# Reordering the TensorE blocks of the pipelined attention and routing iteration, with a swap of two waits in the GpSimd dispatch

A Trainium2 kernel in raw Bass, reviewed for correctness before it was run.

## The reference

~~~python
import numpy as np
import jax
import jax.numpy as jnp
def _softmax(x, axis=-1):
    return jax.nn.softmax(x, axis=axis)
def _gelu(x):
    return jax.nn.gelu(x, approximate=True)
def _silu(x):
    return jax.nn.silu(x)
def _sigmoid(x):
    return jax.nn.sigmoid(x)
def _layernorm(x, axis=-1, eps=1e-05):
    m = jnp.mean(x, axis=axis, keepdims=True)
    v = jnp.var(x, axis=axis, keepdims=True)
    return (x - m) / jnp.sqrt(v + eps)
def _scatter_add(tgt, idx, src, axis=0):
    return tgt.at[idx].add(src)
def _segment_sum(src, seg, n):
    return jax.ops.segment_sum(src, seg, n)
kernel_name = 'mk_early_fusion_d1_tok_img768_r4_755968'
def setup_inputs(seed: int=0):
    np.random.seed(seed)
    _w = jnp.asarray
    def _rec_inputs():
        import jax
        import jax.numpy as jnp
        _rk = jax.random.key(seed)
        x = -0.000222058 + 0.999998 * jax.random.normal(jax.random.fold_in(_rk, 1), (32, 64, 64, 3), jnp.float32)
        txt = -0.00015822 + 0.554492 * jax.random.normal(jax.random.fold_in(_rk, 2), (32, 32, 192), jnp.float32)
        return (x, txt)
    x, txt = _rec_inputs()
    def _L0_tok_setup():
        import jax, jax.numpy as jnp
        import numpy as np
        PATCH = 16
        def _extract_patches(x, p):
            B, H, W, C = x.shape
            x = x.reshape(B, H // p, p, W // p, p, C)
            x = x.transpose(0, 1, 3, 2, 4, 5)
            return x.reshape(B, H // p * (W // p), p * p * C)
        key = jax.random.key(seed)
        k1, k2, k3 = jax.random.split(key, 3)
        B, H, W, C = (128, 64, 64, 3)
        patch_dim = PATCH * PATCH * C
        hidden = 192
        n_patches = H // PATCH * (W // PATCH)
        x = jax.random.normal(k1, (B, H, W, C), dtype=jnp.float32)
        Wp = jax.random.normal(k2, (patch_dim, hidden), dtype=jnp.float32) * 0.02
        b = jnp.zeros((hidden,), dtype=jnp.float32)
        pos_emb = jax.random.normal(k3, (n_patches, hidden), dtype=jnp.float32) * 0.02
        return {'x': x, 'W': Wp, 'b': b, 'pos_emb': pos_emb}
    _L0_tok_all = _L0_tok_setup()
    _L0_tok_in = {k: v for k, v in _L0_tok_all.items() if k in ('W', 'b', 'pos_emb')}
    del _L0_tok_all
    def _L0_attn_setup():
        import jax, jax.numpy as jnp
        import numpy as np
        ROPE_THETA = 10000.0
        def rope(x):
            B, S, D = x.shape
            half = D // 2
            inv_freq = 1.0 / ROPE_THETA ** (jnp.arange(half, dtype=jnp.float32) * 2.0 / D)
            ang = jnp.arange(S, dtype=jnp.float32)[:, None] * inv_freq[None, :]
            cos, sin = (jnp.cos(ang), jnp.sin(ang))
            x1, x2 = (x[..., 0::2], x[..., 1::2])
            r1 = x1 * cos - x2 * sin
            r2 = x1 * sin + x2 * cos
            return jnp.stack([r1, r2], axis=-1).reshape(B, S, D)
        key = jax.random.key(seed)
        ks = jax.random.split(key, 9)
        B, S, D = (4, 512, 192)
        w = 0.02
        return {'X': jax.random.normal(ks[0], (B, S, D), dtype=jnp.float32), 'Wq': jax.random.normal(ks[1], (D, D), dtype=jnp.float32) * w, 'bq': jnp.zeros((D,), dtype=jnp.float32), 'Wk': jax.random.normal(ks[2], (D, D), dtype=jnp.float32) * w, 'bk': jnp.zeros((D,), dtype=jnp.float32), 'Wv': jax.random.normal(ks[3], (D, D), dtype=jnp.float32) * w, 'bv': jnp.zeros((D,), dtype=jnp.float32), 'Wo': jax.random.normal(ks[4], (D, D), dtype=jnp.float32) * w, 'bo': jnp.zeros((D,), dtype=jnp.float32)}
    _L0_attn_all = _L0_attn_setup()
    _L0_attn_in = {k: v for k, v in _L0_attn_all.items() if k in ('Wq', 'bq', 'Wk', 'bk', 'Wv', 'bv', 'Wo', 'bo')}
    del _L0_attn_all
    def _L0_ffn_setup():
        import jax, jax.numpy as jnp
        import numpy as np
        import math
        B, S, D = (4, 1024, 192)
        E = 8
        TOP_K = 2
        H = 512
        CAP_F = 1.25
        EPS = 1e-06
        ALPHA = 1.0
        key = jax.random.key(seed)
        k0, k1, k2, k3 = jax.random.split(key, 4)
        x = jax.random.normal(k0, (B, S, D), jnp.float32)
        gate_w = jax.random.normal(k1, (E, D), jnp.float32) * 0.02
        w13 = jax.random.normal(k2, (E, 2 * H, D), jnp.float32) * 0.02
        w2 = jax.random.normal(k3, (E, D, H), jnp.float32) * 0.02
        norm_w = jnp.ones((E, D), jnp.float32)
        return {'x': x, 'gate_w': gate_w, 'w13': w13, 'w2': w2, 'norm_w': norm_w}
    _L0_ffn_all = _L0_ffn_setup()
    _L0_ffn_in = {k: v for k, v in _L0_ffn_all.items() if k in ('gate_w', 'w13', 'w2', 'norm_w')}
    del _L0_ffn_all
    return {'x': x, 'txt': txt, 'L0_tok_W': _L0_tok_in['W'], 'L0_tok_b': _L0_tok_in['b'], 'L0_tok_pos_emb': _L0_tok_in['pos_emb'], 'L0_attn_Wq': _L0_attn_in['Wq'], 'L0_attn_bq': _L0_attn_in['bq'], 'L0_attn_Wk': _L0_attn_in['Wk'], 'L0_attn_bk': _L0_attn_in['bk'], 'L0_attn_Wv': _L0_attn_in['Wv'], 'L0_attn_bv': _L0_attn_in['bv'], 'L0_attn_Wo': _L0_attn_in['Wo'], 'L0_attn_bo': _L0_attn_in['bo'], 'L0_ffn_gate_w': _L0_ffn_in['gate_w'], 'L0_ffn_w13': _L0_ffn_in['w13'], 'L0_ffn_w2': _L0_ffn_in['w2'], 'L0_ffn_norm_w': _L0_ffn_in['norm_w']}
def reference(x, txt, L0_tok_W, L0_tok_b, L0_tok_pos_emb, L0_attn_Wq, L0_attn_bq, L0_attn_Wk, L0_attn_bk, L0_attn_Wv, L0_attn_bv, L0_attn_Wo, L0_attn_bo, L0_ffn_gate_w, L0_ffn_w13, L0_ffn_w2, L0_ffn_norm_w):
    import jax
    import jax.numpy as jnp
    def _L0_tok_ref(x, W, b, pos_emb):
        import jax, jax.numpy as jnp
        import numpy as np
        PATCH = 16
        def _extract_patches(x, p):
            B, H, W, C = x.shape
            x = x.reshape(B, H // p, p, W // p, p, C)
            x = x.transpose(0, 1, 3, 2, 4, 5)
            return x.reshape(B, H // p * (W // p), p * p * C)
        patches = _extract_patches(x, PATCH)
        proj = jnp.einsum('bnd,dh->bnh', patches, W) + b
        return proj + pos_emb[None, :, :]
    def _L0_attn_ref(X, Wq, bq, Wk, bk, Wv, bv, Wo, bo):
        import jax, jax.numpy as jnp
        import numpy as np
        ROPE_THETA = 10000.0
        def rope(x):
            B, S, D = x.shape
            half = D // 2
            inv_freq = 1.0 / ROPE_THETA ** (jnp.arange(half, dtype=jnp.float32) * 2.0 / D)
            ang = jnp.arange(S, dtype=jnp.float32)[:, None] * inv_freq[None, :]
            cos, sin = (jnp.cos(ang), jnp.sin(ang))
            x1, x2 = (x[..., 0::2], x[..., 1::2])
            r1 = x1 * cos - x2 * sin
            r2 = x1 * sin + x2 * cos
            return jnp.stack([r1, r2], axis=-1).reshape(B, S, D)
        NUM_HEADS = 12
        B, S, D = X.shape
        hd = D // NUM_HEADS
        q = rope(X @ Wq + bq)
        k = rope(X @ Wk + bk)
        v = X @ Wv + bv
        qh = q.reshape(B, S, NUM_HEADS, hd)
        kh = k.reshape(B, S, NUM_HEADS, hd)
        vh = v.reshape(B, S, NUM_HEADS, hd)
        scores = jnp.einsum('bqhd,bkhd->bhqk', qh, kh) / jnp.sqrt(jnp.float32(hd))
        causal = jnp.tril(jnp.ones((S, S), dtype=bool))
        scores = jnp.where(causal[None, None, :, :], scores, -jnp.inf)
        weights = jax.nn.softmax(scores, axis=-1)
        out = jnp.einsum('bhqk,bkhd->bqhd', weights, vh).reshape(B, S, D)
        return out @ Wo + bo
    def _L0_ffn_ref(x, gate_w, w13, w2, norm_w):
        import jax, jax.numpy as jnp
        import numpy as np
        import math
        B, S, D = (4, 1024, 192)
        E = 8
        TOP_K = 2
        H = 512
        CAP_F = 1.25
        EPS = 1e-06
        ALPHA = 1.0
        Bx, Sx, Dx = x.shape
        N = Bx * Sx
        cap = int(math.ceil(CAP_F * TOP_K * N / E))
        xf = x.reshape(N, Dx)
        logits = xf.astype(jnp.float32) @ gate_w.T
        probs = jax.nn.softmax(logits, axis=-1)
        top_p, top_i = jax.lax.top_k(probs, TOP_K)
        w = top_p / jnp.sum(top_p, axis=-1, keepdims=True)
        flat_e = top_i.reshape(-1)
        onehot = jax.nn.one_hot(flat_e, E, dtype=jnp.int32)
        pos = jnp.take_along_axis(jnp.cumsum(onehot, axis=0) - 1, flat_e[:, None], axis=1)[:, 0]
        keep = pos < cap
        didx = flat_e * cap + jnp.minimum(pos, cap - 1)
        safe = jnp.where(keep, didx, E * cap)
        x_rep = jnp.repeat(xf, TOP_K, axis=0)
        buf = jnp.zeros((E * cap + 1, Dx), x.dtype).at[safe].set(x_rep)
        buf = buf[:-1].reshape(E, cap, Dx)
        z = 2.0 * buf
        z = z * jax.lax.rsqrt(jnp.mean(z * z, axis=-1, keepdims=True) + EPS)
        z = z * norm_w[:, None, :]
        gu = jnp.einsum('ecd,ehd->ech', z, w13)
        g, u = jnp.split(gu, 2, axis=-1)
        y = buf + ALPHA * jnp.einsum('ech,edh->ecd', jax.nn.silu(g) * u, w2)
        y_tok = y.reshape(E * cap, Dx)[didx]
        cw = (w.reshape(-1) * keep.astype(w.dtype)).astype(x.dtype)
        out = (cw[:, None] * y_tok).reshape(N, TOP_K, Dx).sum(axis=1)
        return out.reshape(Bx, Sx, Dx)
    h = _L0_tok_ref(x, L0_tok_W, L0_tok_b, L0_tok_pos_emb)
    h = jnp.concatenate([h, txt], axis=1)
    h = h + _L0_attn_ref(_layernorm(h, axis=-1), L0_attn_Wq, L0_attn_bq, L0_attn_Wk, L0_attn_bk, L0_attn_Wv, L0_attn_bv, L0_attn_Wo, L0_attn_bo)
    h = h + _L0_ffn_ref(_layernorm(h, axis=-1), L0_ffn_gate_w, L0_ffn_w13, L0_ffn_w2, L0_ffn_norm_w)
    return h
_drawn_inputs = setup_inputs
def setup_inputs(seed=0):
    import zlib
    import numpy as np
    out = dict(_drawn_inputs(seed))
    spreads = {'L0_tok_b': (0.0, 0.1),
     'L0_attn_bq': (0.0, 0.8),
     'L0_attn_bk': (0.0, 0.8),
     'L0_attn_bv': (0.0, 0.1),
     'L0_attn_bo': (0.0, 0.1),
     'L0_ffn_norm_w': (1.0, 0.6)}
    factors = {'L0_attn_Wq': 8.0, 'L0_attn_Wk': 8.0, 'L0_ffn_w13': 6.339, 'L0_ffn_w2': 6.264}
    for name, (base, spread) in spreads.items():
        noise = np.random.default_rng([zlib.crc32(name.encode()), seed]).standard_normal(out[name].shape)
        drawn = base * np.exp(spread * noise) if base else spread * noise
        out[name] = jnp.asarray(drawn.astype(out[name].dtype))
    for name, factor in factors.items():
        out[name] = (out[name] * factor).astype(out[name].dtype)
    return out
~~~

## The kernel before

This version passed the check below.

Parts that the change does not touch are left out, as marked.

~~~python
from contextlib import ExitStack
import numpy as np
import concourse.bass as bass
from concourse import mybir
F32 = mybir.dt.float32
BF16 = mybir.dt.bfloat16
U32 = mybir.dt.uint32
ALU = mybir.AluOpType
ACT = mybir.ActivationFunctionType
AX = mybir.AxisListType
P = 128
B, IMG, PATCH, CH = 32, 64, 16, 3
NPATCH = (IMG // PATCH) ** 2
PDIM = PATCH * PATCH * CH
PK = PDIM // P
NTXT = 32
S = NPATCH + NTXT
D = 192
D0, D1 = P, D - P
HEADS, HD = 12, 16
HG = HEADS // 4
NT = B // 2
HALF = 64
N = B * S
E, H = 8, 512
MH = H // P
CAP = -(-5 * 2 * N // (4 * E))
CC, CR = 4, CAP // 4
ROW = D + E + 2
W_COL, ID_COL, RMS_COL = D, D + E, D + E + 1
SPP = E * CAP // P
FAR = 1.0e5
LN_EPS, RMS_EPS = 1e-5, 1e-6
assert CAP == 480 and N == 1536
def shape_constants():
# ... lines 36 to 51 left out
    c["mask"] = np.tile(mask, (1, HEADS))
    live = np.zeros(P, bool)
    live[:S] = live[HALF:HALF + S] = True
    experts = np.tile(np.arange(E, dtype=np.float32), (P, 1))
# ... lines 56 to 73 left out
SMALL = SPARE0 + SPP
PEEL = 6
STEPS = {"B": 1, "C": 1, "R1": 3, "R2": 8}
def build(nc, patches, txt, posb, tokb, tokw, wqkv, wo, gate, w13, w2, normw,
          rope, mask, small, order, ident, out):
    slots = nc.dram_tensor("slots", (E * CAP, ROW), F32, kind="Internal").ap()
    fused = nc.dram_tensor("patch_tokens", (B * NPATCH, D), F32, kind="Internal").ap()
    with ExitStack() as ctx:
        def sb(name, shape, dt=F32):
            return ctx.enter_context(nc.sbuf_tensor(name, shape, dt))
        def sem(name):
            return ctx.enter_context(nc.semaphore(name))
# ... lines 86 to 152 left out
        w13a_sb = sb("w13a_sb", [P, 2, 2 * H])
        w13b_sb = sb("w13b_sb", [D1, 2, 2 * H])
        w2_sb = sb("w2_sb", [P, 2, MH, D])
        nw0_sb = sb("nw0_sb", [P, E])
        nw1_sb = sb("nw1_sb", [D1, E])
        zs = sb("zs", [CR, 2, CC, ROW])
        zn = sb("zn", [CR, CC, D])
        z0 = sb("z0", [P, 2, CAP])
        z1 = sb("z1", [D1, 2, CAP])
        sg = sb("sg", [P, 2, CAP])
        hT = sb("hT", [P, MH, CAP])
# ... lines 164 to 166 left out
        bank = [ctx.enter_context(nc.psum_tensor(f"bank{i}", [P, 512], F32)) for i in range(8)]
# ... lines 168 to 174 left out
        s_pre = sem("vector_pre_step")
        s_xn = sem("xn_ready"); s_xt = sem("xn_turned"); s_xT = sem("xT_ready")
        s_qkv = sem("qkv_product"); s_rope = sem("rope_parts"); s_qk = sem("qk_ready")
        s_v = sem("v_ready"); s_qkt = sem("qk_turned"); s_qkT = sem("qkT_ready")
        sA = sem("vector_step_A")
        s_sc = sem("scores"); s_sh = sem("scores_shifted"); s_exp = sem("exp_ready")
# ... lines 181 to 183 left out
        s_oT = sem("oT_ready"); s_proj = sem("projection"); s_var2 = sem("variance2_ready")
        s_rstd2 = sem("rstd2_ready"); s_x2 = sem("x2_ready"); sC = sem("vector_step_C")
        s_res = sem("residual_added"); s_st2 = sem("statistics2"); s_mv2 = sem("mean_variance2")
        s_x2t = sem("x2_turned"); s_x2T = sem("x2T_ready"); s_ssq = sem("square_sum")
        s_ms = sem("mean_square"); s_rms = sem("rms_ready"); s_gate = sem("logits")
        s_lg = sem("logits_copied"); s_top = sem("logits_sorted"); s_choice = sem("choice_ready")
        s_chosen = sem("chosen_ready"); s_diff = sem("logit_gap"); s_ratio = sem("ratio_ready")
        s_hots = sem("hots_ready"); s_pos = sem("positions"); s_slot = sem("slot_ready")
        s_disp = sem("dispatched"); sR1 = sem("vector_step_R1")
        sR2 = sem("vector_step_R2"); s_rowx = sem("row_x_ready")
        s_w = [sem("expert_weights_even"), sem("expert_weights_odd")]; s_nw = sem("norm_w_in")
        s_zs = [sem("slots_in_even"), sem("slots_in_odd")]
# ... lines 196 to 200 left out
        def pipeline(eng, iteration):
            def stages(i):
                return ([0 <= i - k < NT for k in range(5)]
                        + [i % 2 == 1 and 5 <= i <= NT + 3, i % 2 == 0 and 6 <= i <= NT + 4])
            for i in range(PEEL):
                iteration(i, i // 2, i, i % 4, *stages(i))
# ... lines 207 to 212 left out
        def _(sp):
# ... lines 214 to 217 left out
            sp.dma_start(tokb_sb[:, :], tokb).then_inc(s_posb, 16)
            sp.dma_start(ident_sb[:, :], ident).then_inc(s_const, 16)
            sp.wait_ge(s_gaps, 1)
            tx = txt.rearrange("(t two) s d -> two s t d", two=2)
            for two in range(2):
                at = two * HALF + NPATCH
                sp.dma_start(h_all[at:at + NTXT, :, :], tx[two]).then_inc(s_txt, 16)
            sp.dma_start(rope_sb[:, :, :], rope.rearrange("p (a b) -> p a b", a=2)).then_inc(s_const, 16)
            sp.dma_start(mask_sb[:, :, :], mask.rearrange("p (a b) -> p a b", a=HEADS)).then_inc(s_const, 16)
            sp.dma_start(small_sb[:, :], small).then_inc(s_const, 16)
            sp.dma_start(orderf_sb[:, :], order).then_inc(s_const, 16)
            sp.dma_start(wqkv0_sb[:, :], wqkv[0:P, :]).then_inc(s_wqkv, 16)
            sp.dma_start(wqkv1_sb[:, :], wqkv[P:D + 1, :]).then_inc(s_wqkv, 16)
            sp.dma_start(wo0_sb[:, :], wo[0:P, :]).then_inc(s_wo, 16)
            sp.dma_start(wo1_sb[:, :], wo[P:D + 1, :]).then_inc(s_wo, 16)
            sp.dma_start(gate_sb[:, 0, :], gate[0:P, :]).then_inc(s_wo, 16)
            sp.dma_start(gate_sb[0:D1, 1, :], gate[P:D, :]).then_inc(s_wo, 16)
            sp.wait_ge(s_ptok, 4)
            sp.dma_start(fused.rearrange("(g p) d -> p g d", p=P), ptok_sb[:, :, :]).then_inc(s_ptok_out, 16)
            sp.wait_ge(s_ptok_out, 16)
            fu = fused.rearrange("(t two s) d -> two s t d", two=2, s=NPATCH)
            for two in range(2):
                sp.dma_start(h_all[two * HALF:two * HALF + NPATCH, :, :], fu[two]).then_inc(s_ptok_in, 16)
            sp.wait_ge(s_zero, 1)
            sp.dma_start(slots.rearrange("(p r) c -> p r c", p=P), zero_sb[:, :, :]).then_inc(s_slots0, 16)
# ... lines 243 to 246 left out
            def load_weights(e, par):
                sp.dma_start(w13a_sb[:, par, :], w13[bass.ds(e * D, P), :]).then_inc(s_w[par], 16)
                sp.dma_start(w13b_sb[:, par, :], w13[bass.ds(e * D + P, D1), :]).then_inc(s_w[par], 16)
                sp.dma_start(w2_sb[:, par, :, :],
                             w2[bass.ds(e * H, H), :].rearrange("(m p) d -> p m d", p=P)).then_inc(s_w[par], 16)
# ... lines 252 to 255 left out
            load_weights(1, 1)
            sp.wait_ge(s_x2, NT)
            ho = out[0:N, :].rearrange("(b s) d -> b s d", s=S).rearrange("(t two) s d -> two s t d", two=2)
            for two in range(2):
                sp.dma_start(ho[two], h_all[two * HALF:two * HALF + S, :, :]).then_inc(s_h_out, 16)
            sp.wait_ge(s_disp, 32 * NT)
            load_slots(0, 0)
            load_slots(1, 1)
            with sp.Fori(1, E // 2) as pair:
                for par in range(2):
                    e = pair * 2
                    sp.wait_ge(s_down, 2 * (e + (par - 1)))
                    load_weights(e + par, par)
                    sp.wait_ge(s_yw, CC * (e + (par - 1)))
                    sp.wait_ge(s_tok, e + (par - 1))
                    load_slots(e + par, par)
        @block.tensor
        def _(pe):
            pe.wait_ge(s_tokw, 16)
            pe.wait_ge(s_patch, 32)
            for g in range(4):
                for k in range(PK):
                    mm = pe.matmul(bank[g][:, 0:D], patch_sb[:, k, g * P:(g + 1) * P], tokw_sb[:, k, :],
                                   start=(k == 0), stop=(k == PK - 1))
                mm.then_inc(s_pe_tok, 1)
            pe.wait_ge(s_const, 16 * 5)
            pe.wait_ge(s_wqkv, 32)
            pe.wait_ge(s_wo, 64)
            pe.wait_ge(s_ones, 1)
            pe.wait_ge(s_ptok, 4)
            def iteration(i, half, i0, quad, a, b, c, d, m, r1, r2):
                par = quad % 2
                if a:
                    pe.wait_ge(s_xn, i + 1)
                    if i0 >= 1:
                        pe.wait_ge(s_rope, i)
                    pe.transpose(bank[4][:, 0:P], xn[:, 0:D0], ident_sb[:, :])
                    pe.transpose(bank[4][0:D1, P:2 * P], xn[:, D0:D], ident_sb[:, :]).then_inc(s_xt, 1)
                if b:
                    pe.wait_ge(s_qkT, 2 * i)
                    if i0 >= 2:
                        pe.wait_ge(s_pT, 2 * (i - 1))
                    q = 1 - par
                    for j in range(4):
                        for g in range(HG):
                            for lo in (0, HALF):
                                mm = pe.matmul(bank[j][lo:lo + HALF, g * S:(g + 1) * S],
                                               qkT[32 * j:32 * j + HD, q, 0, g, lo:lo + HALF],
                                               qkT[32 * j:32 * j + HD, q, 1, g, lo:lo + S],
                                               start=True, stop=True)
                    mm.then_inc(s_sc, 1)
                if a:
                    pe.wait_ge(s_xT, i + 1)
                    x0 = xT0[:, :, :, :].rearrange("p a b c -> p (a b c)")
                    x1 = xT1[:, :, :, :].rearrange("p a b c -> p (a b c)")
                    pe.matmul(bank[4][:, 0:2 * D], x0[:, HALF:3 * HALF], wqkv0_sb[:, 0:2 * D], start=True, stop=False)
                    pe.matmul(bank[4][:, 0:2 * D], x1[:, HALF:3 * HALF], wqkv1_sb[:, 0:2 * D], start=False, stop=True)
                    if i0 >= 1:
                        pe.wait_ge(s_v, 4 * i)
                    for two in range(2):
                        o = bank[5][:, two * D:(two + 1) * D]
                        pe.matmul(o, x0[:, two * P:(two + 1) * P], wqkv0_sb[:, 2 * D:3 * D], start=True, stop=False)
                        mm = pe.matmul(o, x1[:, two * P:(two + 1) * P], wqkv1_sb[:, 2 * D:3 * D], start=False, stop=True)
                    mm.then_inc(s_qkv, 1)
                if c:
                    pe.wait_ge(s_pT, 2 * (i - 1))
                    pe.wait_ge(s_v, 4 * (i - 1))
                    if i0 >= 3:
                        pe.wait_ge(s_res, i - 2)
                    for p in range(HEADS // 2):
                        for two in range(2):
                            lo = two * HALF
                            w = 2 * (HD + 1)
                            mm = pe.matmul(bank[6][lo:lo + HALF, p * w:(p + 1) * w],
                                           pT[:, par, p, lo:lo + HALF],
                                           vbd[:, par, two, p, :, :].rearrange("p a b -> p (a b)"),
                                           start=True, stop=True)
                    mm.then_inc(s_pv, 1)
                if b:
                    pe.wait_ge(s_exp, i)
                    for p in range(HEADS // 2):
                        mm = pe.transpose(bank[p // 3][:, (p % 3) * P:(p % 3 + 1) * P],
                                          pr[:, 2 * p:2 * p + 2, :].rearrange("p a b -> p (a b)"), ident_sb[:, :])
                        if p % 3 == 2:
                            mm.then_inc(s_pt, 1)
                if r1:
                    pe.wait_ge(s_hots, half - 1)
                    pe.wait_ge(s_lg, i - 3)
                    p0 = 2 * P
                    pe.matmul(bank[7][:, p0:p0 + E], order_sb[:, 0:P], hots[:, 0, :], start=True, stop=True)
                    pe.matmul(bank[7][:, p0 + E:p0 + 2 * E], order_sb[:, 0:P], hots[:, 1, :], start=True, stop=False)
                    pe.matmul(bank[7][:, p0 + E:p0 + 2 * E], order_sb[:, P:2 * P], hots[:, 0, :], start=False, stop=True)
                    pe.matmul(bank[7][:, p0 + 2 * E:p0 + 3 * E], order_sb[:, P:2 * P], hots[:, 0, :], start=True, stop=False)
                    pe.matmul(bank[7][:, p0 + 2 * E:p0 + 3 * E], order_sb[:, P:2 * P], hots[:, 1, :],
                              start=False, stop=True).then_inc(s_pos, 1)
                if d:
                    pe.wait_ge(s_x2, i - 2)
                    if i0 >= 4:
                        pe.wait_ge(s_lg, i - 3)
                    if i0 >= 6 and not par:
                        pe.wait_ge(sR2, STEPS["R2"] * (half - 3) + 2)
                    pe.transpose(bank[7][:, 0:P], x2[:, 1 - par, 0:D0], ident_sb[:, :])
                    pe.transpose(bank[7][0:D1, P:2 * P], x2[:, 1 - par, D0:D], ident_sb[:, :]).then_inc(s_x2t, 1)
                if c:
                    pe.wait_ge(s_att, i - 1)
                    pe.transpose(bank[6][:, 0:P], att[:, 0:D0], ident_sb[:, :])
                    pe.transpose(bank[6][0:D1, P:2 * P], att[:, D0:D], ident_sb[:, :]).then_inc(s_ot, 1)
                if a:
                    pe.wait_ge(s_qk, i + 1)
                    if b:
                        pe.wait_ge(s_scread, i)
                    for r in range(2):
                        for g in range(HG):
                            mm = pe.transpose(bank[2 + r][:, g * P:(g + 1) * P],
                                              qk[:, r, 4 * g:4 * g + 4, :].rearrange("p a b -> p (a b)"), ident_sb[:, :])
                        mm.then_inc(s_qkt, 1)
                if d:
                    pe.wait_ge(s_x2T, i - 2)
                    pe.matmul(bank[7][:, 0:E], x2T0[:, :], gate_sb[:, 0, :], start=True, stop=False)
                    pe.matmul(bank[7][:, 0:E], x2T1[:, :], gate_sb[0:D1, 1, :], start=False, stop=True).then_inc(s_gate, 1)
                if c:
                    pe.wait_ge(s_oT, i - 1)
                    pe.matmul(bank[6][:, 0:D], oT0[:, :], wo0_sb[:, :], start=True, stop=False)
                    pe.matmul(bank[6][:, 0:D], oT1[:, :], wo1_sb[:, :], start=False, stop=True).then_inc(s_proj, 1)
            pipeline(pe, iteration)
            def turn(e, par):
                pe.wait_ge(s_zn, CC * (e + 1))
                for c in range(CC):
                    pe.transpose(bank[4][:, c * CR:(c + 1) * CR], zn[:, c, 0:D0], ident_sb[0:CR, 0:CR])
                    mm = pe.transpose(bank[5][0:D1, c * CR:(c + 1) * CR], zn[:, c, D0:D], ident_sb[0:CR, 0:CR])
                mm.then_inc(s_zt, 1)
            def expert(e, e0, par, more):
                pe.wait_ge(s_w[par], 24 * (e - par) + 48)
                pe.wait_ge(s_z, 2 * (e + 1))
                for m in range(MH):
                    q = 2 * (m % 2)
                    if e0 >= 1 or m >= 2:
                        pe.wait_ge(s_hT, MH * e + m - 1)
                    for r in range(2):
                        cols = slice(r * H + m * P, r * H + (m + 1) * P)
                        pe.matmul(bank[q + r][:, 0:CAP], w13a_sb[:, par, cols], z0[:, par, :], start=True, stop=False)
                        mm = pe.matmul(bank[q + r][:, 0:CAP], w13b_sb[:, par, cols], z1[:, par, :], start=False, stop=True)
                    mm.then_inc(s_up, 1)
                if more:
                    turn(e + 1, 1 - par)
                pe.wait_ge(s_hT, MH * (e + 1))
                for c in range(CC):
                    if c % 2 == 0 and e0 >= 1:
                        pe.wait_ge(s_yx, 2 * e + (c // 2 - 1))
                    for m in range(MH):
                        mm = pe.matmul(bank[6 + c // 2][0:CR, (c % 2) * D:(c % 2 + 1) * D],
                                       hT[:, m, c * CR:(c + 1) * CR], w2_sb[:, par, m, :],
                                       start=(m == 0), stop=(m == MH - 1))
                    if c % 2 == 1:
                        mm.then_inc(s_down, 1)
            turn(0, 0)
            expert(0, 0, 0, True)
# ... lines 413 to 416 left out
            expert(E - 2, E - 2, 0, True)
            expert(E - 1, E - 1, 1, False)
        @block.scalar
        def _(act):
            act.wait_ge(s_ones, 1)
            def iteration(i, half, i0, quad, a, b, c, d, m, r1, r2):
                par = quad % 2
                if a:
                    act.wait_ge(s_xt, i + 1)
                    if i0 >= 1:
                        act.wait_ge(s_qkv, i)
                    for n, xT, at in ((P, xT0, 0), (D1, xT1, P)):
                        turned = bank[4][0:n, at:at + P].rearrange("p (a c) -> p a c", a=2)
                        ins = act.copy(xT[0:n, :, :, :], turned.unsqueeze(2).to_broadcast([n, 2, 2, HALF]))
                    ins.then_inc(s_xT, 1)
                if d:
                    act.wait_ge(s_x2, i - 2)
                    if i0 >= 5:
                        act.wait_ge(s_ms, i - 4)
                    act.activation(squares[:, :], x2[:, 1 - par, :], ACT.Square, scale=D ** -0.5,
                                   accum_out=ssq[:, 1 - par:2 - par]).then_inc(s_ssq, 1)
                    if i0 >= 6:
                        act.wait_ge(s_disp, 32 * (i - 6))
                    act.copy(rows[:, (quad + 1) % 4, 0:D],
                             x2[:, 1 - par, :]).then_inc(s_rowx, 1)
                if r1:
                    act.wait_ge(s_diff, half - 1)
                    if i0 >= 6:
                        act.wait_ge(sR2, STEPS["R2"] * (half - 2))
                    act.activation(ratio[:, :], gapd[:, :], ACT.Exp).then_inc(s_ratio, 1)
                if b:
# ... lines 448 to 452 left out
                if a:
                    act.wait_ge(s_qkv, i + 1)
                    if i0 >= 2:
                        act.wait_ge(s_pv, i - 1)
                    for two in range(2):
                        for odd in range(2):
                            lo = odd * HALF
                            act.copy(vbd[lo:lo + HALF, par, two, :, odd, 0:HD],
                                     bank[5][lo:lo + HALF, two * D:(two + 1) * D].rearrange(
                                         "p (a b d) -> p a b d", b=2, d=HD)[:, :, odd, :]).then_inc(s_v, 1)
                if b:
                    for r in range(2):
                        act.wait_ge(s_pt, 2 * (i - 1) + r + 1)
                        if r == 0 and i0 >= 3:
                            act.wait_ge(s_pv, i - 2)
                        act.copy(pT[:, 1 - par, 3 * r:3 * r + 3, :].rearrange("p a b -> p (a b)"),
                                 bank[r][:, 0:3 * P]).then_inc(s_pT, 1)
                if d:
                    act.wait_ge(s_x2t, i - 2)
                    if i0 >= 4:
                        act.wait_ge(s_gate, i - 3)
                    act.copy(x2T0[:, :], bank[7][:, 0:P])
                    act.copy(x2T1[:, :], bank[7][0:D1, P:2 * P]).then_inc(s_x2T, 1)
                if c:
                    act.wait_ge(s_ot, i - 1)
                    if i0 >= 3:
                        act.wait_ge(s_proj, i - 2)
                    act.copy(oT0[:, :], bank[6][:, 0:P])
                    act.copy(oT1[0:D1, :], bank[6][0:D1, P:2 * P]).then_inc(s_oT, 1)
                if a:
                    for r in range(2):
                        act.wait_ge(s_qkt, 2 * i + r + 1)
                        if r == 0 and (i0 >= 2):
                            act.wait_ge(s_sc, i - 1)
                        act.copy(qkT[:, par, r, :, :].rearrange("p a b -> p (a b)"),
                                 bank[2 + r][:, 0:3 * P]).then_inc(s_qkT, 1)
            pipeline(act, iteration)
            def prepare(e, e0, par):
# ... lines 491 to 494 left out
                act.mul(z0[:, par, :], bank[4][:, 0:CAP], nw0_sb[:, bass.ds(idx, 1)]).then_inc(s_z, 1)
                act.mul(z1[:, par, :], bank[5][0:D1, 0:CAP], nw1_sb[:, bass.ds(idx, 1)]).then_inc(s_z, 1)
            def expert(e, e0, par, more):
                for m in range(MH):
# ... lines 499 to 504 left out
                for c in range(CC):
                    act.wait_ge(s_yx, 2 * e + c // 2 + 1)
                    if e0 >= 1 and c == 0:
                        act.wait_ge(s_add, 64 * e)
                    act.mul(yw[:, c, :], yx[:, c, :], zs[:, par, c, bass.ds(e + W_COL, 1)]).then_inc(s_yw, 1)
# ... lines 510 to 519 left out
        def _(dve):
# ... lines 521 to 529 left out
            dve.memset(vbd[0:HALF, :, :, :, 0, HD:HD + 1], 1.0)
            dve.memset(vbd[HALF:P, :, :, :, 1, HD:HD + 1], 1.0).then_inc(s_ones, 1)
            dve.wait_ge(s_posb, 32)
            dve.tensor_tensor(posb_sb[:, :], posb_sb[:, :], tokb_sb[:, :], ALU.add).then_inc(s_posum, 1)
# ... lines 534 to 559 left out
            def steps(sem_, name, t):
                k = [0]
                def link(ins, wait=True):
                    k[0] += 1
                    ins.then_inc(sem_, 1)
                    if wait:
                        dve.wait_ge(sem_, STEPS[name] * t + k[0])
                def done():
                    assert k[0] == STEPS[name], (name, k[0])
                return link, done
            norm1(0, 0)
            def iteration(i, half, i0, quad, a, b, c, d, m, r1, r2):
                par = quad % 2
                if d:
                    dve.wait_ge(s_rstd2, i - 2)
                    if i0 >= 5:
                        dve.wait_ge(s_rowx, i - 4)
                        dve.wait_ge(s_x2t, i - 4)
                    dve.tensor_scalar(x2[:, 1 - par, :], h_all[:, bass.ds(i - 3, 1), :].rearrange("p a d -> p (a d)"),
                                      mv2[:, 0:1], rstd2[:, :], ALU.subtract, ALU.mult).then_inc(s_x2, 1)
                if m:
                    q = par
                    dve.wait_ge(s_gate, i - 3)
                    dve.tensor_copy(lg[:, :], bank[7][:, 0:E]).then_inc(s_lg, 1)
                    dve.wait_ge(s_ones, 1)
                    dve.wait_ge(s_lg, i - 3)
                    dve.max(top[:, q, :], lg[:, :]).then_inc(s_top, 1)
                    dve.wait_ge(s_ones, 1)
# ... lines 588 to 593 left out
                if r1:
                    link, done = steps(sR1, "R1", half - 2)
                    dve.tensor_tensor(gapd[:, :], top[:, :, 1], top[:, :, 0], ALU.subtract).then_inc(s_diff, 1)
                    ex = small_sb[:, EXP0:EXP0 + E].unsqueeze(1).to_broadcast([P, 4, E])
# ... lines 598 to 600 left out
                    link(dve.tensor_scalar(base[:, :], chosen[:, :], float(CAP), small_sb[:, GAP0:GAP0 + 1],
                                           ALU.mult, ALU.add), wait=False)
                    link(dve.tensor_copy(over[:, :], chosen[:, :]), wait=False)
                    done()
                if r2:
                    link, done = steps(sR2, "R2", half - 3)
                    dve.wait_ge(s_pos, half - 2)
                    p0 = 2 * P
                    link(dve.tensor_tensor(pos[:, :, :], bank[7][:, p0:p0 + 2 * E].rearrange("p (a e) -> p a e", a=2),
                                           count[:, :].unsqueeze(1).to_broadcast([P, 2, E]), ALU.add))
                    link(dve.tensor_tensor(count[:, :], bank[7][:, p0 + 2 * E:p0 + 3 * E], count[:, :], ALU.add), wait=False)
                    dve.tensor_tensor(posk[:, :, :, :], hot[:, :, :, :],
                                      pos[:, :, :].unsqueeze(2).to_broadcast([P, 2, 2, E]), ALU.mult)
                    dve.wait_ge(s_ratio, half - 2)
                    link(dve.tensor_scalar(total[:, :], ratio[:, :], 1.0, None, ALU.add))
                    link(dve.tensor_reduce(pk[:, :], posk[:, :, :, :].rearrange("p a b e -> p (a b) e"), AX.X, ALU.add),
                         wait=False)
                    link(dve.reciprocal(wts[:, :, 0], total[:, :]))
                    link(dve.tensor_tensor(base[:, :], base[:, :], pk[:, :], ALU.add), wait=False)
                    dve.tensor_tensor(wts[:, :, 1], wts[:, :, 0], ratio[:, :], ALU.mult)
                    link(dve.tensor_scalar(over[:, :], pk[:, :], float(CAP), FAR, ALU.is_ge, ALU.mult))
                    if i0 >= 6:
                        dve.wait_ge(s_disp, 64 * (half - 3))
                    dve.tensor_tensor(slot[:, :],
                                      over[:, :], base[:, :], ALU.add)
                    link(dve.tensor_tensor(wk[:, :, :, :], hot[:, :, :, :],
                                           wts[:, :, :].unsqueeze(3).to_broadcast([P, 2, 2, E]), ALU.mult))
                    dve.tensor_tensor(rows[:, (quad + 2) % 4:(quad + 2) % 4 + 2, W_COL:W_COL + E], wk[:, :, 0, :], wk[:, :, 1, :],
                                      ALU.add).then_inc(s_slot, 1)
                    done()
                if b:
# ... lines 632 to 646 left out
                if a:
                    dve.wait_ge(s_qkv, i + 1)
                    if i0 >= 1:
                        dve.wait_ge(s_qk, i)
                    q2 = bank[4][:, 0:2 * D]
                    dve.tensor_tensor(rc[:, :], q2, rope_sb[:, 0, :], ALU.mult)
                    pairs = q2.rearrange("p (n two) -> p n two", two=2)
                    rs2 = rs[:, :].rearrange("p (n two) -> p n two", two=2)
                    sn2 = rope_sb[:, 1, :].rearrange("p (n two) -> p n two", two=2)
                    dve.tensor_tensor(rs2[:, :, 0], pairs[:, :, 1], sn2[:, :, 0], ALU.mult)
                    dve.tensor_tensor(rs2[:, :, 1], pairs[:, :, 0], sn2[:, :, 1], ALU.mult).then_inc(s_rope, 1)
                if c:
# ... lines 659 to 664 left out
                    dve.tensor_tensor(att[:, :].rearrange("p (h d) -> p h d", h=HEADS), o4[:, :, 0:HD],
                                      rden[:, :].unsqueeze(2).to_broadcast([P, HEADS, HD]),
                                      ALU.mult).then_inc(s_att, 1)
                if a and i0 + 1 < NT:
                    norm1(i + 1, i0 + 1)
                if c:
# ... lines 671 to 695 left out
            def expert(e, e0, par, more):
                if more:
                    scale(e + 1, e0 + 1, 1 - par)
                for m in range(MH):
                    dve.wait_ge(s_silu, MH * e + m + 1)
                    if e0 >= 1 and m == 0:
                        dve.wait_ge(s_down, 2 * e)
                    dve.tensor_tensor(hT[:, m, :], sg[:, m % 2, :], bank[2 * (m % 2) + 1][:, 0:CAP],
                                      ALU.mult).then_inc(s_hT, 1)
                for r in range(2):
                    dve.wait_ge(s_down, 2 * e + r + 1)
                    if e0 >= 1 and r == 0:
                        dve.wait_ge(s_yw, CC * e)
                    dve.tensor_tensor(yx[:, 2 * r:2 * r + 2, :],
                                      bank[6 + r][0:CR, 0:2 * D].rearrange("p (a d) -> p a d", a=2),
                                      zs[:, par, 2 * r:2 * r + 2, 0:D], ALU.add).then_inc(s_yx, 1)
            scale(0, 0, 0)
            expert(0, 0, 0, True)
            expert(1, 1, 1, True)
            with dve.Fori(1, E // 2 - 1) as pair:
                expert(pair * 2, 2, 0, True)
                expert(pair * 2 + 1, 3, 1, True)
            expert(E - 2, E - 2, 0, True)
            expert(E - 1, E - 1, 1, False)
        @block.gpsimd
        def _(pool):
            pool.memset(h_all[32:64, :, :], 0.0)
            pool.memset(h_all[96:P, :, :], 0.0).then_inc(s_gaps, 1)
            pool.wait_ge(s_const, 16 * 5)
            pool.wait_ge(s_stat, 1)
            pool.tensor_tensor(rstd1[:, :], ve1[:, :], small_sb[:, POW0:POW0 + NT], ALU.pow).then_inc(s_rstd1, 1)
            pool.wait_ge(s_slots0, 16)
            def iteration(i, half, i0, quad, a, b, c, d, m, r1, r2):
                par = quad % 2
                if d:
                    q = 1 - par
                    pool.wait_ge(s_ssq, i - 2)
                    pool.tensor_tensor(ms[:, q:q + 1], ssq[:, q:q + 1], small_sb[:, EPS0:EPS0 + 1],
                                       ALU.add).then_inc(s_ms, 1)
                    pool.wait_ge(s_ms, i - 2)
                    if i0 >= 6:
                        pool.wait_ge(s_disp, 32 * (i - 6))
                        pool.wait_ge(s_ms, i - 2)
                    r = (quad + 1) % 4
                    pool.tensor_copy(rows[:, r, ID_COL:ID_COL + 1], small_sb[:, bass.ds(i + (IDS0 - 3), 1)])
                    pool.tensor_tensor(rows[:, r, RMS_COL:RMS_COL + 1], ms[:, q:q + 1],
                                       small_sb[:, POW0:POW0 + 1], ALU.pow).then_inc(s_rms, 1)
                if a:
                    pool.wait_ge(s_rope, i + 1)
                    if i0 >= 1:
                        pool.wait_ge(s_qkt, 2 * i)
                    pool.tensor_tensor(qk[:, :, :, 0:HD].rearrange("p a h d -> p (a h) d"),
                                       rc[:, :].rearrange("p (h d) -> p h d", d=HD),
                                       rs[:, :].rearrange("p (h d) -> p h d", d=HD), ALU.add).then_inc(s_qk, 1)
                for t, q in ([(i - 6, par)] if i0 >= 6 else []) + ([(i - 5, 1)] if i0 == NT + 4 else []):
                    pool.wait_ge(s_ones, 1)
                    pool.wait_ge(s_slot, half - 2)
                    pool.wait_ge(s_rms, t + 1)
                    pool.wait_ge(s_rowx, t + 1)
                    for k in range(2):
                        pool.indirect_dma_start(
                            out=slots, out_offset=bass.IndirectOffsetOnAxis(
                                ap=slot[:, 2 * q + k:2 * q + k + 1], axis=0),
                            in_=rows[:, (quad + 2 + (q - par)) % 4, :], in_offset=None,
                            bounds_check=E * CAP - 1, oob_is_err=False).then_inc(s_disp, 16)
                if c:
                    pool.wait_ge(s_var2, i - 1)
                    if i0 >= 3:
                        pool.wait_ge(s_x2, i - 2)
                    pool.tensor_tensor(rstd2[:, :], ve2[:, :], small_sb[:, POW0:POW0 + 1],
                                       ALU.pow).then_inc(s_rstd2, 1)
            pipeline(pool, iteration)
            pool.wait_ge(s_h_out, 48)
            for e in range(E):
                pool.wait_ge(s_tok, e + 1)
                if e >= 1:
                    pool.wait_ge(s_add, 64 * e)
                for c in range(CC):
                    pool.wait_ge(s_yw, CC * e + c + 1)
                    pool.indirect_dma_start(
                        out=out, out_offset=bass.IndirectOffsetOnAxis(ap=tok[:, e % 2, c:c + 1], axis=0),
                        in_=yw[:, c, :], in_offset=None,
                        bounds_check=N + CAP - 1, oob_is_err=True, compute_op=ALU.add).then_inc(s_add, 16)
            pool.wait_ge(s_add, 64 * E)
_INS = ["patches", "txt", "posb", "tokb", "tokw", "wqkv", "wo", "gate", "w13", "w2", "normw",
        "rope", "mask", "small", "order", "ident"]
def kernel(x, txt, L0_tok_W, L0_tok_b, L0_tok_pos_emb, L0_attn_Wq, L0_attn_bq, L0_attn_Wk, L0_attn_bk,
           L0_attn_Wv, L0_attn_bv, L0_attn_Wo, L0_attn_bo, L0_ffn_gate_w, L0_ffn_w13, L0_ffn_w2,
           L0_ffn_norm_w):
    import concourse.bacc as bacc
    from concourse.bass_utils import run_bass_kernel_spmd
    g = IMG // PATCH
    a = {k: np.asarray(v) for k, v in locals().copy().items() if isinstance(v, np.ndarray) or hasattr(v, "dtype")}
    flat = a["x"].reshape(B, g, PATCH, g, PATCH, CH).transpose(2, 4, 5, 0, 1, 3).reshape(PK, P, B * NPATCH)
    arrays = {
        "patches": flat.transpose(1, 0, 2),
        "txt": a["txt"],
        "posb": np.tile(a["L0_tok_pos_emb"], (P // NPATCH, 1)),
        "tokb": np.tile(a["L0_tok_b"][None, :], (P, 1)),
        "tokw": a["L0_tok_W"].reshape(PK, P, D).transpose(1, 0, 2),
        "wqkv": np.concatenate([
            np.concatenate([a["L0_attn_Wq"], a["L0_attn_Wk"], a["L0_attn_Wv"]], axis=1),
# ... lines 798 to 804 left out
    }
    nc = bacc.Bacc("TRN2", target_bir_lowering=False, num_devices=1)
    feeds, args = {}, []
    for name in _INS:
        arr = np.ascontiguousarray(arrays[name])
        feeds[f"in_{name}"] = arr
        args.append(nc.dram_tensor(f"in_{name}", arr.shape, mybir.dt.from_np(arr.dtype), kind="ExternalInput").ap())
    args.append(nc.dram_tensor("out_rows", (N + CAP, D), F32, kind="ExternalOutput").ap())
# ... lines 813 to 816 left out
~~~

## The change

The TensorE stream inside each pipeline iteration is rearranged so that work whose inputs are already available runs first. The attention-times-V product of stage c moves ahead of the QKV projection, and the `x2` transposes of stage d move ahead of the probability transposes. TensorE then has useful work while the softmax exponentials are still in progress, and the routing stage receives its transposed rows earlier. In the dispatch loop on GpSimd, the wait for `s_slot` now stands before the wait for `s_ones`.

~~~diff
--- before.py
+++ after.py
@@ -303,21 +303,8 @@
                                                qkT[32 * j:32 * j + HD, q, 0, g, lo:lo + HALF],
                                                qkT[32 * j:32 * j + HD, q, 1, g, lo:lo + S],
                                                start=True, stop=True)
                     mm.then_inc(s_sc, 1)
-                if a:
-                    pe.wait_ge(s_xT, i + 1)
-                    x0 = xT0[:, :, :, :].rearrange("p a b c -> p (a b c)")
-                    x1 = xT1[:, :, :, :].rearrange("p a b c -> p (a b c)")
-                    pe.matmul(bank[4][:, 0:2 * D], x0[:, HALF:3 * HALF], wqkv0_sb[:, 0:2 * D], start=True, stop=False)
-                    pe.matmul(bank[4][:, 0:2 * D], x1[:, HALF:3 * HALF], wqkv1_sb[:, 0:2 * D], start=False, stop=True)
-                    if i0 >= 1:
-                        pe.wait_ge(s_v, 4 * i)
-                    for two in range(2):
-                        o = bank[5][:, two * D:(two + 1) * D]
-                        pe.matmul(o, x0[:, two * P:(two + 1) * P], wqkv0_sb[:, 2 * D:3 * D], start=True, stop=False)
-                        mm = pe.matmul(o, x1[:, two * P:(two + 1) * P], wqkv1_sb[:, 2 * D:3 * D], start=False, stop=True)
-                    mm.then_inc(s_qkv, 1)
                 if c:
                     pe.wait_ge(s_pT, 2 * (i - 1))
                     pe.wait_ge(s_v, 4 * (i - 1))
                     if i0 >= 3:
@@ -330,8 +317,29 @@
                                            pT[:, par, p, lo:lo + HALF],
                                            vbd[:, par, two, p, :, :].rearrange("p a b -> p (a b)"),
                                            start=True, stop=True)
                     mm.then_inc(s_pv, 1)
+                if a:
+                    pe.wait_ge(s_xT, i + 1)
+                    x0 = xT0[:, :, :, :].rearrange("p a b c -> p (a b c)")
+                    x1 = xT1[:, :, :, :].rearrange("p a b c -> p (a b c)")
+                    pe.matmul(bank[4][:, 0:2 * D], x0[:, HALF:3 * HALF], wqkv0_sb[:, 0:2 * D], start=True, stop=False)
+                    pe.matmul(bank[4][:, 0:2 * D], x1[:, HALF:3 * HALF], wqkv1_sb[:, 0:2 * D], start=False, stop=True)
+                    if i0 >= 1:
+                        pe.wait_ge(s_v, 4 * i)
+                    for two in range(2):
+                        o = bank[5][:, two * D:(two + 1) * D]
+                        pe.matmul(o, x0[:, two * P:(two + 1) * P], wqkv0_sb[:, 2 * D:3 * D], start=True, stop=False)
+                        mm = pe.matmul(o, x1[:, two * P:(two + 1) * P], wqkv1_sb[:, 2 * D:3 * D], start=False, stop=True)
+                    mm.then_inc(s_qkv, 1)
+                if d:
+                    pe.wait_ge(s_x2, i - 2)
+                    if i0 >= 4:
+                        pe.wait_ge(s_lg, i - 3)
+                    if i0 >= 6 and not par:
+                        pe.wait_ge(sR2, STEPS["R2"] * (half - 3) + 2)
+                    pe.transpose(bank[7][:, 0:P], x2[:, 1 - par, 0:D0], ident_sb[:, :])
+                    pe.transpose(bank[7][0:D1, P:2 * P], x2[:, 1 - par, D0:D], ident_sb[:, :]).then_inc(s_x2t, 1)
                 if b:
                     pe.wait_ge(s_exp, i)
                     for p in range(HEADS // 2):
                         mm = pe.transpose(bank[p // 3][:, (p % 3) * P:(p % 3 + 1) * P],
@@ -347,16 +355,8 @@
                     pe.matmul(bank[7][:, p0 + E:p0 + 2 * E], order_sb[:, P:2 * P], hots[:, 0, :], start=False, stop=True)
                     pe.matmul(bank[7][:, p0 + 2 * E:p0 + 3 * E], order_sb[:, P:2 * P], hots[:, 0, :], start=True, stop=False)
                     pe.matmul(bank[7][:, p0 + 2 * E:p0 + 3 * E], order_sb[:, P:2 * P], hots[:, 1, :],
                               start=False, stop=True).then_inc(s_pos, 1)
-                if d:
-                    pe.wait_ge(s_x2, i - 2)
-                    if i0 >= 4:
-                        pe.wait_ge(s_lg, i - 3)
-                    if i0 >= 6 and not par:
-                        pe.wait_ge(sR2, STEPS["R2"] * (half - 3) + 2)
-                    pe.transpose(bank[7][:, 0:P], x2[:, 1 - par, 0:D0], ident_sb[:, :])
-                    pe.transpose(bank[7][0:D1, P:2 * P], x2[:, 1 - par, D0:D], ident_sb[:, :]).then_inc(s_x2t, 1)
                 if c:
                     pe.wait_ge(s_att, i - 1)
                     pe.transpose(bank[6][:, 0:P], att[:, 0:D0], ident_sb[:, :])
                     pe.transpose(bank[6][0:D1, P:2 * P], att[:, D0:D], ident_sb[:, :]).then_inc(s_ot, 1)
@@ -747,10 +747,10 @@
                     pool.tensor_tensor(qk[:, :, :, 0:HD].rearrange("p a h d -> p (a h) d"),
                                        rc[:, :].rearrange("p (h d) -> p h d", d=HD),
                                        rs[:, :].rearrange("p (h d) -> p h d", d=HD), ALU.add).then_inc(s_qk, 1)
                 for t, q in ([(i - 6, par)] if i0 >= 6 else []) + ([(i - 5, 1)] if i0 == NT + 4 else []):
+                    pool.wait_ge(s_slot, half - 2)
                     pool.wait_ge(s_ones, 1)
-                    pool.wait_ge(s_slot, half - 2)
                     pool.wait_ge(s_rms, t + 1)
                     pool.wait_ge(s_rowx, t + 1)
                     for k in range(2):
                         pool.indirect_dma_start(
~~~

## The check

The check is the build for the chip, then a run in the instruction-level simulator with its race detector on. The run must end, and the outputs must be finite and agree with the reference within bounds. The ways it can end:

A. it passes
B. a data race: two accesses to the same memory (SBUF, PSUM or DRAM) that nothing orders, a PSUM bank conflict among them
C. a semaphore race: a wait that different increments can meet, or an increment or clear that is not ordered with a wait and can change what the wait sees
D. deadlock or hang: instructions wait on each other for ever, whether the build finds the cycle, the simulator stops, or the run times out
E. NaN or inf turns up in an output or on the way
F. wrong values: finite, but they differ from the reference by more than the check allows
G. a read of memory that was never written or still holds another tile's data, or an access out of bounds
H. the build refuses the kernel: no space, an operand or instruction that the hardware rules do not allow, or a check of the builder such as low-precision accumulation
I. the chip stops the program with an error

## The review, before the run

The change alters only program order on PE and the order of two waits on Pool. Every ordering that relied on PE's old block order has to be checked again.

**Bank 7: least trusted.** Three PE blocks of the pipeline iteration write it:
- the d transposes, columns 0:256;
- the gate logits, columns 0:8;
- the r1 position matmuls, columns 256:280, all 128 partitions.

Three groups of reads exist in the pipeline iteration:
- ACT reads columns 0:256 in `act.copy(x2T0[:, :], bank[7][:, 0:P])` and the `x2T1` copy;
- DVE reads `lg`;
- DVE reads the positions in r2.

The old order was r1, d transposes, ACT copies, gate. Gate waits for `s_x2T`, so no PE write to bank 7 fell between `s_x2t` and the ACT copies.

The new order is d transposes (incrementing `s_x2t`), pt transposes, r1 matmuls, and later gate. Once `s_x2t` has fired, ACT may read bank 7. PE's r1 block waits only for `s_hots >= half - 1` and `s_lg >= i - 3`.

Neither wait covers this iteration's ACT copies. `s_lg` is DVE's read of the previous iteration's logits. `s_hots` cannot depend on this iteration's `s_x2T`: the old PE order waited for it before issuing these very transposes, and that version ran to the end.

In the other direction, ACT's copies wait for `s_x2t` and `s_gate >= i - 3`, and in program order follow the pT copies (`s_pt`). PE signals all of these before the r1 matmuls, and ACT never waits on `s_pos`. The pair is therefore unordered both ways.

This happens whenever r1 and d are both true: odd i from 5 to 17, seven trips. At i = 17, b is false, so not even the pt transposes stand between the d transposes and r1 on PE.

The columns are disjoint, but the Trainium skill's PSUM page counts a TensorE write and a ScalarE read in the same bank and quadrant as a collision whatever the columns. The code already follows that rule. `pe.wait_ge(sR2, STEPS["R2"] * (half - 3) + 2)` holds the transposes until DVE has read columns the transposes never touch. r1's `s_lg` wait does the same for the logits. The missing guard is `pe.wait_ge(s_x2T, i - 2)` before r1 when d is active.

**Other bank 7 pairs.** `s_lg` and the even-trip `sR2` wait moved with the d block and still cover both DVE reads. Gate against ACT is still ordered by `s_x2T`.

**Bank 6.** The pv matmuls still wait for `s_res >= i - 2`, the previous projection's reader. The att transposes still wait for `s_att`. Safe.

**Banks 4 and 5.** QKV still waits for `s_xT` and `s_v >= 4*i`, and the xn transposes for `s_rope`. Safe.

**Banks 0 to 3.** Scores, pt and qk transposes keep their relative order and waits. Safe.

**vbd and pT reuse.** ACT overwrites `vbd` after `s_pv >= i - 1`, which this iteration's pv raises. That increment now comes before `s_qkv`, which is only earlier. pv needs `s_pT` 2(i-1), reached in iteration i-1, and `s_v` 4(i-1), reached earlier still. Safe.

**Deadlock.** PE now needs `s_x2 >= i - 2`, `s_lg` and, on even trips, two r2 steps before the pt transposes. DVE produces these from the previous iteration's `s_rstd2`, `s_gate` and `s_pos`, before its own b block. No cycle. Increment counts per trip are unchanged.

**Pool waits.** Both waits must still pass before the indirect DMA, so swapping them changes no ordering.

**Accumulation and numerics.** Each start/stop group in bank 7 remains contiguous on PE, so no group's written bits are cleared midway. Operands, shapes and indices are the same, and each moved block keeps its waits on its producers, so no new uninitialised read appears.

The remaining chance of a pass is that the detector compares only bytes, or that timing hides the overlap. On most trips ACT's pT copies do delay the x2T copies past a short run of matmuls.

A 9%, B 86%, C 1%, D 2%, E 0%, F 1%, G 0%, H 0%, I 1%.

Forecast: B.

## The result

The version failed with a data race.

~~~text
PsumBankConflict: PSUM bank conflict (core 0): Activation READ(bank7) and the earlier PE WRITE(bank7) both use PSUM bank 7, partitions 0-31, and nothing orders them: the earlier instruction is PE instruction #327 and engine Activation is only synchronized with PE instructions through #322. Two engines may not access one 2048-byte PSUM bank within the same 32-partition quadrant at the same time, reads included and whether or not their bytes overlap (here partitions 0-127 on PE and 0-127 on Activation): the bank is one single-ported RAM per partition and the hardware does not arbitrate. On trn2 the NEFF runs to completion and NRT reports TRAINIUM_NC_ERROR_TYPE_PSUM_COLLISION (NRT_EXEC_COMPLETED_WITH_ERR, code 1004), a colliding read can return corrupted data and a colliding Activation or DVE write is mostly dropped; measured for every pairing of a PE write, an Activation read or write and a DVE read or write in one block, clean across quadrants and across banks. Order the two with a semaphore wait, or put them on different banks. (neuron-cc's scheduler fences such pairs, in a pass concourse does not run; Tile serializes the accesses to each PSUM bank.)
Prior Instruction I-582 :  PE Matmult out=[dt.float32@bank7_set+272:[[512, 128], [1, 8]]] in=[dt.bfloat16@hots_set+8:[[16, 128], [1, 8]], dt.bfloat16@order_sb_set+128:[[256, 128], [1, 128]]] start_tensor_calc=False stop_tensor_calc=True tile_size=(128, 128) tile_position=(0, 0)  update:S[positions]++1
Current Instruction I-1778 : ACT TensorCopy wait:S[logits]>=2 out=[dt.float32@x2T0_set:[[128, 128], [1, 128]]] in=[dt.float32@bank7_set:[[512, 128], [1, 128]]] 
~~~

## The repair

A later version passed the same check. Against the failing version:

~~~diff
--- before.py
+++ after.py
@@ -325,43 +325,43 @@
                     pe.matmul(bank[4][:, 0:2 * D], x0[:, HALF:3 * HALF], wqkv0_sb[:, 0:2 * D], start=True, stop=False)
                     pe.matmul(bank[4][:, 0:2 * D], x1[:, HALF:3 * HALF], wqkv1_sb[:, 0:2 * D], start=False, stop=True)
                     if i0 >= 1:
                         pe.wait_ge(s_v, 4 * i)
                     for two in range(2):
                         o = bank[5][:, two * D:(two + 1) * D]
                         pe.matmul(o, x0[:, two * P:(two + 1) * P], wqkv0_sb[:, 2 * D:3 * D], start=True, stop=False)
                         mm = pe.matmul(o, x1[:, two * P:(two + 1) * P], wqkv1_sb[:, 2 * D:3 * D], start=False, stop=True)
                     mm.then_inc(s_qkv, 1)
+                if r1:
+                    pe.wait_ge(s_hots, half - 1)
+                    pe.wait_ge(s_lg, i - 3)
+                    p0 = 2 * P
+                    pe.matmul(bank[7][:, p0:p0 + E], order_sb[:, 0:P], hots[:, 0, :], start=True, stop=True)
+                    pe.matmul(bank[7][:, p0 + E:p0 + 2 * E], order_sb[:, 0:P], hots[:, 1, :], start=True, stop=False)
+                    pe.matmul(bank[7][:, p0 + E:p0 + 2 * E], order_sb[:, P:2 * P], hots[:, 0, :], start=False, stop=True)
+                    pe.matmul(bank[7][:, p0 + 2 * E:p0 + 3 * E], order_sb[:, P:2 * P], hots[:, 0, :], start=True, stop=False)
+                    pe.matmul(bank[7][:, p0 + 2 * E:p0 + 3 * E], order_sb[:, P:2 * P], hots[:, 1, :],
+                              start=False, stop=True).then_inc(s_pos, 1)
                 if d:
                     pe.wait_ge(s_x2, i - 2)
                     if i0 >= 4:
                         pe.wait_ge(s_lg, i - 3)
                     if i0 >= 6 and not par:
                         pe.wait_ge(sR2, STEPS["R2"] * (half - 3) + 2)
                     pe.transpose(bank[7][:, 0:P], x2[:, 1 - par, 0:D0], ident_sb[:, :])
                     pe.transpose(bank[7][0:D1, P:2 * P], x2[:, 1 - par, D0:D], ident_sb[:, :]).then_inc(s_x2t, 1)
                 if b:
                     pe.wait_ge(s_exp, i)
                     for p in range(HEADS // 2):
                         mm = pe.transpose(bank[p // 3][:, (p % 3) * P:(p % 3 + 1) * P],
                                           pr[:, 2 * p:2 * p + 2, :].rearrange("p a b -> p (a b)"), ident_sb[:, :])
                         if p % 3 == 2:
                             mm.then_inc(s_pt, 1)
-                if r1:
-                    pe.wait_ge(s_hots, half - 1)
-                    pe.wait_ge(s_lg, i - 3)
-                    p0 = 2 * P
-                    pe.matmul(bank[7][:, p0:p0 + E], order_sb[:, 0:P], hots[:, 0, :], start=True, stop=True)
-                    pe.matmul(bank[7][:, p0 + E:p0 + 2 * E], order_sb[:, 0:P], hots[:, 1, :], start=True, stop=False)
-                    pe.matmul(bank[7][:, p0 + E:p0 + 2 * E], order_sb[:, P:2 * P], hots[:, 0, :], start=False, stop=True)
-                    pe.matmul(bank[7][:, p0 + 2 * E:p0 + 3 * E], order_sb[:, P:2 * P], hots[:, 0, :], start=True, stop=False)
-                    pe.matmul(bank[7][:, p0 + 2 * E:p0 + 3 * E], order_sb[:, P:2 * P], hots[:, 1, :],
-                              start=False, stop=True).then_inc(s_pos, 1)
                 if c:
                     pe.wait_ge(s_att, i - 1)
                     pe.transpose(bank[6][:, 0:P], att[:, 0:D0], ident_sb[:, :])
                     pe.transpose(bank[6][0:D1, P:2 * P], att[:, D0:D], ident_sb[:, :]).then_inc(s_ot, 1)
                 if a:
                     pe.wait_ge(s_qk, i + 1)
                     if b:
                         pe.wait_ge(s_scread, i)
                     for r in range(2):
~~~

## Which parts matter

Each of these was run through the same check:

- only the part of the repair at lines 334 to 334 (from `if d:`) of the failing version: failed with a data race, as before
- only the part of the repair at lines 349 to 358 (from `if r1:`) of the failing version: deadlocked ("DeadlockException: Deadlock detected! / simulate(): machine quiescent with 26 timeline(s) still parked — deadlock: /   core 0 I-2645: parked on SemWait { wait: SyncWait { sync_type: semaphore, id: 163, ant_name: Some("positions"), wait_mode: sem_ge_reg, wait_value: None, wait_reg: Some("DVE_tmp_2642") }, receive_overhead_ns: 7 }")

## Why

The race is on PSUM bank 7, between the r1 position matmuls on PE and the copies of the transposed `x2` on ACT. The r1 block writes columns 256 to 279: `p0 = 2 * P`, then three groups of `E` = 8 columns. ACT reads columns 0 to 127 in `act.copy(x2T0[:, :], bank[7][:, 0:P])`. No byte is shared, but bank and partitions are. The Trainium skill's page "PSUM — Partial Sum Buffer" counts that as a collision when the two run at the same time.

Before the change PE ran the r1 block first and the d transposes after it. ACT's copies wait with `act.wait_ge(s_x2t, i - 2)`, and `s_x2t` rises on the second d transpose. The skill's page "TensorE: Matmul & The Clock Gate" says matmuls complete in program order. That one wait therefore also ordered the copies after the r1 matmuls, though nothing in that wait names r1.

The change moved the d block ahead of the probability transposes and so ahead of r1. `s_x2t` can now rise before the r1 matmuls have run. ACT's other shown waits on PE up to the copies (`s_pt`, `s_gate` at `i - 3`, earlier ones) are also met by PE instructions before r1. No ACT wait shown is on `s_pos`. In the other direction the r1 block's own waits are on `s_hots` and `s_lg`, and the `s_lg` value it needs is DVE's copy of the previous trip's logits. The pair is unordered.

The message fits.
- The PE instruction writes `bank7_set+272`, which is `p0 + 2 * E`, and carries `update:S[positions]++1`. It is the last r1 matmul.
- The ACT instruction is the `x2T0` copy, with `wait:S[logits]>=2`. Since `i - 3 = 2`, the trip is i = 5, the first on which r1 is true (odd i from 5) and d is true as well.
- ACT is synchronised through #322 and the write is #327. Five matmuls make up r1. If only they are counted, #322 is the last probability transpose, the one ACT's `s_pt` wait covers. The numbering itself is not shown.

The repair moves the whole r1 block to just before `if d:`. PE again runs r1, then the d transposes, so `s_x2t` once more comes after r1. This is real ordering, not a silenced check. r1's own waits still order it after DVE's read of the previous logits.

The repair is one move, printed as an insertion and a deletion, and the part runs show that neither half is enough.
- The insertion alone leaves the old r1 block after the d transposes. That run failed with a data race again; its message is not shown.
- The deletion alone removes r1 altogether. In code order the waiter is DVE's r2 block, `dve.wait_ge(s_pos, half - 2)`, first reached at i = 6 with a needed value of 1. The only shown increment of `s_pos` is in PE's r1 block, first due at i = 5 and now gone. No engine holds it back; nothing raises it. DVE parks on "positions".

The repaired version keeps the attention-times-V product ahead of the QKV projection, the d transposes ahead of the probability transposes, and the swapped Pool waits. Those are not the fault in themselves; moving d past r1 is.

A `pe.wait_ge(s_x2T, i - 2)` before r1 on trips where d is true should also order the pair; not run. The evidence does not show whether the other six trips with both r1 and d (odd i from 7 to 17) would have been reported too, though the code has the same shape there.

## On a chip

It can do harm on a chip: the Trainium skill's page "PSUM — Partial Sum Buffer" says a TensorE write and a ScalarE read in one bank and quadrant at the same time end in `PSUM_COLLISION` with status 1004, and the read can return wrong data even at disjoint columns. Here such a read could corrupt `x2T0` or `x2T1`, and with them the routing logits. Whether the two accesses overlap in time on a given run depends on timing, which nothing shown measures.

## The review in hindsight

The forecast was right, and so was the place: the bank, both instructions and, as the reported trip i = 5 is one of the seven it named, the trip. The deciding step was to list the PE writers and the readers of bank 7 in the pipeline iteration, and to notice that in the old order "no PE write to bank 7 fell between `s_x2t` and the ACT copies". It then checked both directions instead of stopping at one. It ruled out `s_hots` as hidden cover by the old order, which needed it before these same transposes. It also did not let disjoint columns excuse the pair.

The guard it calls missing, `pe.wait_ge(s_x2T, i - 2)`, is a different cure from the one that ran and is not run. One doubt it kept was that timing could hide the overlap, "On most trips ACT's pT copies do delay the x2T copies past a short run of matmuls". The message rests on what ACT is synchronised with ("only synchronized with PE instructions through #322"), so such a delay gave no cover.

## What to carry to other kernels

When blocks on one engine's stream change places, list for each semaphore increment which earlier instructions of that stream it silently covered, and check that each is still in front of it. A wait on a later block's semaphore may be the only thing ordering an earlier block that has no semaphore pair of its own with the waiting engine. Do this per PSUM bank and quadrant, not per byte, since two engines at disjoint columns of one bank and quadrant can still collide. A block that moves must be moved whole: left in both places it raced again here, and left in neither it starved its waiter.
